# A change to a kernel

A Trainium2 kernel in raw Bass. Each change is traced through the code before it is run; then its result is given, and at the end why.

## The inputs

The reference program's inputs, by name, type and shape:

~~~text
x: float32 [2048, 256]
adj: float32 [2048, 2048]
L0_gnn_Wq: float32 [256, 2048]
L0_gnn_Wk: float32 [256, 2048]
L0_gnn_Wv: float32 [256, 2048]
L0_gnn_Wout: float32 [2048, 256]
L1_gnn_W1: float32 [256, 64]
L1_gnn_W2: float32 [64, 64]
L1_gnn_W3: float32 [256, 64]
L1_gnn_U1: float32 [2, 256, 256]
L1_gnn_U2: float32 [2, 256, 256]
L1_gnn_U3: float32 [2, 256, 256]
L1_gnn_gamma: float32 [256]
L1_gnn_beta: float32 [256]
L2_gnn_W: float32 [256, 256]
L2_gnn_b: float32 [256]
L3_gnn_weight: float32 [256, 256]
~~~

## The kernel

This version passes the check below. Parts that the changes do not touch are left out, as marked.

~~~python
from contextlib import ExitStack
import concourse.bass as bass
from concourse import mybir
F32 = mybir.dt.float32
F16 = mybir.dt.float16
BF16 = mybir.dt.bfloat16
I32 = mybir.dt.int32
U32 = mybir.dt.uint32
ALU = mybir.AluOpType
ACT = mybir.ActivationFunctionType
X = mybir.AxisListType.X
ABSMAX = bass.bass_isa.ReduceOp.absmax
ds = bass.ds
P = 128
N, D, HEADS = 2048, 256, 8
T = N // P
KC = D // P
CH = N // (N // HEADS)
ROWS = N // HEADS
BANK = 512
# ... lines 21 to 23 left out
P_SCALE = 32768.0
VW_SCALE = 2.0 ** -7
LN_EPS = 1e-5
A_SCALE = 64.0
# ... lines 28 to 34 stand in the diff
        self.engine, self.sem, self.base, self.n = engine, sem, base, 0
    def __call__(self, ins):
        self.note(ins)
        self.wait()
    def wait(self):
        self.engine.wait_ge(self.sem, self.base + self.n)
# ... lines 41 to 54 left out
def build(nc, a, out):
    g = ExitStack()
    def sb(stack, name, shape, dt=F32):
        return stack.enter_context(nc.sbuf_tensor(name, shape, dt))
    def ps(stack, name, shape, dt=F32):
        return stack.enter_context(nc.psum_tensor(name, shape, dt))
    with g:
        def phase(run, *args, **kwargs):
            own = []
            def sem(name):
                own.append(nc.alloc_semaphore(name))
                return own[-1]
            run(nc, sb, ps, sem, *args, **kwargs)
            nc.clear_and_free_semaphores(own)
# ... lines 69 to 74 stand in the diff
        winv = sb(g, "winv", [P, 4])
        sc = sb(g, "sc", [P, 8])
        halfp = sb(g, "halfp", [P, T])
        deg = sb(g, "deg", [P, 2, T])
        with ExitStack() as c:
            WH = [sb(c, f"w{n}_hi", [P, KC, N], F16) for n in "qkv"]
            WL = [sb(c, f"w{n}_lo", [P, KC, N], F16) for n in "qkv"]
            hT_hi = sb(c, "hT_hi", [P, KC, N], F16)
            hT_lo = sb(c, "hT_lo", [P, KC, N], F16)
            phase(setup, a, bias_d, acc, ident, am, winv, sc, halfp, WH, WL, hT_hi, hT_lo)
            phase(adjacency, a["adj"], bias_d, at_d, sc, ident, deg)
            phase(attend, a["L0_gnn_Wout"], bias_d, acc, ident, winv, sc, WH, WL, hT_hi, hT_lo)
        scales = sb(g, "scales", [P, 4, T])
        ident16 = sb(g, "ident16", [P, P], BF16)
# ... lines 89 to 134 stand in the diff
        phase(finish, acc, out)
def setup(nc, sb, ps, sem, a, bias_d, acc, ident, am, winv, sc, halfp, WH, WL, hT_hi, hT_lo):
    w_loaded, x_loaded, rest_loaded = sem("w_loaded"), sem("x_loaded"), sem("rest_loaded")
    dve, pool = sem("setup_dve"), sem("setup_pool")
    extremes, largest, powers, w_hi, stats_done = sem("extremes"), sem("largest"), sem("powers"), sem("w_hi"), sem("stats_done")
    rstd_done, centred, rectified, h_tp, h_hi, h_lo = (sem(s) for s in ("rstd_done", "centred", "rectified", "h_tp", "h_hi", "h_lo"))
# ... lines 141 to 149 left out
        block = nc.Block()
# ... lines 151 to 226 left out
            def _(pe):
                pe.wait_ge(ident_made, 1)
                pe.wait_ge(rectified, T)
                for b in range(2 * T // 4):
                    k, t0 = b % KC, b // KC * 4
                    if b >= 2:
                        pe.wait_ge(h_lo, b - 1)
                    for t in range(4):
                        last = nc.tensor.transpose(tp[b % 2][:, t * P:(t + 1) * P], hx[:, t0 + t, k * P:(k + 1) * P], ident[:, :])
                    last.then_inc(h_tp, 1)
def adjacency(nc, sb, ps, sem, adj, bias_d, at_d, sc, ident, deg):
    loaded = [sem(f"adj_loaded{q}") for q in range(2)]
    (doubled, made, dve, tposed, hi_done, lo_done, out_free) = (
        sem("adj_" + s) for s in ("doubled", "made", "dve", "tposed", "hi", "lo", "out_free"))
    stored = [sem(f"bias_stored{q}") for q in range(2)]
    at_stored = [sem(f"at_stored{q}") for q in range(2)]
    rows = adj.rearrange("(q p c) m -> c q p m", q=2, p=P, c=CH)
    with ExitStack() as c:
        A = [sb(c, f"adj_rows{q}", [P, N]) for q in range(2)]
        W = [sb(c, f"adj_twice{q}", [P, N]) for q in range(2)]
# ... lines 247 to 251 left out
        TP = [ps(c, f"adj_tp{n}", [P, BANK]) for n in range(4)]
        FREE = 2
        block = nc.Block()
# ... lines 255 to 337 left out
def attend(nc, sb, ps, sem, wout, bias_d, acc, ident, winv, sc, WH, WL, hT_hi, hT_lo):
    (wo_loaded, wo_hi_s, wo_lo_s, proj, proj_hi, bank_free, scores, logits_read, bias_loaded, maxed, exped, tposed,
     pt_hi, pt_free, av_done, av_free, chain) = (sem("att_" + s) for s in (
        "wo_loaded", "wo_hi", "wo_lo", "proj", "proj_hi", "bank_free", "scores", "logits_read", "bias_loaded", "maxed",
        "exped", "tposed", "pt_hi", "pt_free", "av_done", "av_free", "chain"))
# ... lines 343 to 346 left out
    with ExitStack() as c:
        VT = [sb(c, f"qvT_{n}", [P, KC, N], F16) for n in ("hi", "lo")]
        KT = [sb(c, f"kT_{n}", [P, KC, N], F16) for n in ("hi", "lo")]
        VW = [sb(c, f"vw_{n}", [P, T, D], F16) for n in ("hi", "lo")]
        WO = [sb(c, f"wo_{n}", [P, KC, D], F16) for n in ("hi", "lo")]
# ... lines 352 to 354 left out
        PT = [sb(c, f"pT_{n}", [P, T, P], F16) for n in ("hi", "lo")]
# ... lines 356 to 358 left out
        TP = [ps(c, f"tp{n}", [P, BANK]) for n in range(2)]
        AV = [ps(c, f"av{n}", [P, D]) for n in range(2)]
        bank = [L[b // 2][:, b % 2 * BANK:(b % 2 + 1) * BANK] for b in range(4)]
# ... lines 362 to 368 left out
        block = nc.Block()
        with block:
            @block.sync
            def _(sp):
                with sp.Fori(0, HEADS) as h:
                    sp.wait_ge(wo_lo_s, h + 1)
                    sp.dma_start(wo_st[:, :, :], wo_rows[ds(h, 1), :, :, :].rearrange("a p k d -> p (a k) d")).then_inc(wo_loaded, 16)
                    with sp.Fori(0, T // 2) as j:
                        for par in range(2):
                            i = 16 * h + 2 * j + par
                            sp.wait_ge(logits_read, 2 * i + 2)
                            sp.dma_start(B[par][:, :], bias_d[ds(2 * j + par, 1), :, :].rearrange("a p m -> p (a m)")).then_inc(bias_par[par], 16)
# ... lines 381 to 497 left out
            def _(v):
# ... lines 499 to 547 left out
                with v.Fori(0, HEADS) as h:
# ... lines 549 to 563 left out
                    with v.Fori(0, T // 2 - 1) as j:
                        link = Chain(v, chain, h * (5 * T) + 2 + j * 10)
                        item(16 * h + 2 * j, 2 * j, 0, True, link)
                        item(16 * h + 2 * j + 1, 2 * j + 1, 1, True, link)
# ... lines 568 to 580 stand in the diff
            @block.sync
            def _(sp):
                sp.dma_start(row[:, 0:D], a["L1_gnn_gamma"].rearrange("(a d) -> a d", a=1)).then_inc(loaded, 16)
                sp.dma_start(row[:, D:2 * D], a["L1_gnn_beta"].rearrange("(a d) -> a d", a=1)).then_inc(loaded, 16)
# ... lines 585 to 594 stand in the diff
                link(nc.vector.memset(ones[:, :], 1.0))
# ... lines 596 to 601 stand in the diff
                                               op0=ALU.add, op1=ALU.add).then_inc(bases, 1)
# ... lines 603 to 608 stand in the diff
            def _(pl):
                pl.wait_ge(bases, 1)
# ... lines 611 to 622 stand in the diff
        row, ones = sb(c, "l2_b_row", [1, D]), sb(c, "l2_ones", [1, P])
        tp, bc = ps(c, "l2_tp", [P, BANK]), ps(c, "l2_bc", [P, D])
        block = nc.Block()
        with block:
# ... lines 627 to 638 stand in the diff
                        nc.tensor.transpose(tp[:, k * D + o * P:k * D + (o + 1) * P], w0[:, o, k * P:(k + 1) * P], ident[:, :])
                nc.tensor.matmul(bc[:, :], ones[:, :], row[:, :], start=True, stop=True).then_inc(turned, 1)
            @block.vector
            def _(v):
                nc.vector.memset(ones[:, :], 1.0).then_inc(one, 1)
# ... lines 644 to 655 stand in the diff
                normalize_stats(nc, v, link, src, stats, mv)
# ... lines 657 to 662 stand in the diff
                        ins.then_inc(centred, 1)
                    else:
                        link(ins)
                        link(nc.vector.tensor_tensor(dst[:, t, :], dst[:, t, :], gb[:, 0, :], ALU.mult))
                        link(nc.vector.tensor_tensor(dst[:, t, :], dst[:, t, :], gb[:, 1, :], ALU.add))
                        nc.vector.tensor_tensor(add[:, t, :], add[:, t, :], dst[:, t, :], ALU.add).then_inc(centred, 1)
            @block.gpsimd
            def _(pl):
                pl.wait_ge(stats_done, 1)
                nc.gpsimd.tensor_tensor(rstd[:, :], rstd[:, :], halfp[:, :], ALU.pow).then_inc(rstd_done, 1)
            @block.scalar
            def _(s):
                if gb is None:
                    for t in range(T):
                        s.wait_ge(centred, t + 1)
                        nc.scalar.activation(dst[:, t, :], dst[:, t, :], ACT.Relu, scale=scale).then_inc(pool, 1)
def split_rows(nc, sb, ps, sem, name, src, parts, scale, row_scale=None):
    scaled, dve, cut = (sem(f"{name}_{s}") for s in ("scaled", "dve", "cut"))
    with ExitStack() as c:
        rest = sb(c, name + "_rest", [P, T, D])
        block = nc.Block()
        with block:
            @block.scalar
            def _(s):
                for t in range(T):
                    nc.scalar.activation(rest[:, t, :], src[:, t, :], ACT.Copy,
                                         scale=scale if row_scale is None else row_scale[:, t:t + 1]).then_inc(scaled, 1)
            @block.vector
            def _(v):
                link = Chain(v, dve)
                for t in range(T):
                    v.wait_ge(scaled, t + 1)
                    for n, part in enumerate(parts):
                        link(nc.vector.tensor_copy(part[:, t, :], rest[:, t, :]))
                        if n < len(parts) - 1:
                            link(nc.vector.tensor_tensor(rest[:, t, :], rest[:, t, :], part[:, t, :], ALU.subtract))
def add_row(nc, sb, ps, sem, name, acc, row):
    added = sem(name + "_added")
    block = nc.Block()
    with block:
        @block.vector
        def _(v):
# ... lines 705 to 721 stand in the diff
                        pe.wait_ge(done, t - 1)
                    for k in range(KC):
# ... lines 724 to 730 stand in the diff
                        w1, w2, w3, QT, KT = logits
                        for n, w in ((0, w1), (1, w3)):
                            for k in range(KC):
                                last = nc.tensor.matmul(QK[b][:, n * P:(n + 1) * P], w[:, k, :], xT[b][:, k * P:(k + 1) * P],
# ... lines 735 to 740 left out
            def _(s):
                for t in range(T):
                    b = t % 2
                    s.wait_ge(tp_s, t + 1)
                    nc.scalar.activation(xT[b][:, :], TP[b][:, :], ACT.Copy).then_inc(xt_s, 1)
                    if logits:
                        s.wait_ge(q_s, t + 1)
                        nc.scalar.activation(qs[b][:, :], QK[b][:, 0:P], ACT.Copy).then_inc(qc_s, 1)
# ... lines 749 to 763 left out
def diffuse(nc, sb, ps, sem, name, at_d, ident, ident16, target, jobs, relu=False):
    at_loaded = [sem(f"{name}_at_loaded{n}") for n in range(2)]
    prod, xs_s, tp_s, xt_s, u_s, u_free, dve = (sem(f"{name}_{s}") for s in (
        "product", "scaled", "turned", "xt", "weighted", "free", "dve"))
    R = sum(len(j[2]) for j in jobs)
    J = len(jobs)
    results = [(n, r) for n, j in enumerate(jobs) for r in j[2]]
    with ExitStack() as c:
        AT = [sb(c, f"{name}_at{n}", [P, 2, T, P], F16) for n in range(2)]
        xs = [sb(c, f"{name}_xs{n}", [P, D]) for n in range(2)]
        rest = sb(c, f"{name}_rest", [P, D])
        xT = [sb(c, f"{name}_xT{n}", [P, D]) for n in range(2)]
        rsc = sb(c, f"{name}_row_scales", [P, 2, T])
        PR = [[ps(c, f"{name}_pr{n}_{m}", [P, D]) for m in range(2)] for n in range(J)]
        TP = [ps(c, f"{name}_tp{n}", [P, D]) for n in range(2)]
        UP = [ps(c, f"{name}_up{n}", [P, D]) for n in range(2)]
        block = nc.Block()
        with block:
            @block.sync
            def _(sp):
                with sp.Fori(0, T // 2) as j:
                    for b in range(2):
                        sp.wait_ge(xs_s, R * (2 * j + b) + R)
                        sp.dma_start(AT[b][:, :, :, :].rearrange("p x m n -> p (x m n)"),
                                     at_d[ds(2 * j + b, 1), :, :].rearrange("a p m -> p (a m)")).then_inc(at_loaded[b], 16)
# ... lines 789 to 862 left out
            def _(v):
# ... lines 864 to 900 left out
                with v.Fori(0, T // 2 - 1) as j:
# ... lines 902 to 904 left out
                    add(2 * j + 1, 1, link)
                    cut(2 * j + 2, 0, link)
                    assert link.n == 2 * per
                link = Chain(v, dve, head + per + per * (T - 2))
# ... lines 909 to 941 stand in the diff
                        pe.wait_ge(exped, i)
                    for b in range(4):
                        last = nc.tensor.matmul(L[:, b * BANK:(b + 1) * BANK], QT[:, i * P:(i + 1) * P], KT[:, b * BANK:(b + 1) * BANK],
                                                start=True, stop=True)
                    last.then_inc(scores, 1)
                def multiply(g, k):
                    i = G * g + k
                    pe.wait_ge(masked_s, i + 1)
                    for q in range(4):
                        if 4 * i + q >= 2:
                            pe.wait_ge(lo_s, 4 * i + q - 1)
# ... lines 953 to 979 stand in the diff
                    if g >= 2:
                        s.wait_ge(prod_s, G * (g - 2) + k + 1)
                    nc.scalar.activation(e[:, g % 2, k, :], L[:, :], ACT.Exp, bias=nmax[:, i:i + 1], scale=1.0,
                                         accum_out=Z[:, i:i + 1]).then_inc(exped, 1)
                def halves(g, k):
                    i = G * g + k
                    for q in range(4):
                        s.wait_ge(tp_s, 4 * i + q + 1)
                        nc.scalar.activation(PT[0][:, 4 * q:4 * q + 4, :].rearrange("p a b -> p (a b)"), TP[q % 2][:, :], ACT.Copy,
                                             scale=P_SCALE).then_inc(hi_s, 1)
                        stage = staging[q % 2]
                        if 4 * i + q >= 2:
# ... lines 992 to 998 stand in the diff
                    for k in range(G):
                        if g:
# ... lines 1001 to 1015 stand in the diff
                def link(ins):
                    v.drain()
                def peak(g, k):
                    i = G * g + k
                    v.wait_ge(scores, i + 1)
# ... lines 1021 to 1061 stand in the diff
                    v.wait_ge(exped, G * g + G)
                    link(nc.vector.tensor_scalar(target, Z[:, G * g:G * g + G], P_NUC, None, ALU.mult))
# ... lines 1064 to 1097 stand in the diff
                    peak(0, k)
                for g in range(GROUPS):
                    search(g)
def finish(nc, sb, ps, sem, acc, out):
    stored = sem("out_stored")
    block = nc.Block()
    with block:
        @block.sync
        def _(sp):
            for q in range(2):
                sp.dma_start(nodes(out)[:, :, q, :], acc[:, :, :].rearrange("p (c q) d -> p c q d", q=2)[:, :, q, :]).then_inc(stored, 16)
            sp.wait_ge(stored, 32)
_INS = ["x", "adj", "L0_gnn_Wq", "L0_gnn_Wk", "L0_gnn_Wv", "L0_gnn_Wout", "L1_gnn_W1", "L1_gnn_W2", "L1_gnn_W3", "L1_gnn_U1",
        "L1_gnn_U2", "L1_gnn_U3", "L1_gnn_gamma", "L1_gnn_beta", "L2_gnn_W", "L2_gnn_b", "L3_gnn_weight"]
def kernel(**inputs):
# ... lines 1113 to 1118 left out
    for name in _INS:
        a = _np.ascontiguousarray(inputs[name])
        arrays[f"in_{name}_dram"] = a
        args[name] = nc.dram_tensor(f"in_{name}_dram", a.shape, _mybir.dt.from_np(a.dtype), kind="ExternalInput").ap()
# ... lines 1123 to 1126 left out
~~~

## The check

Each version is built for the chip and then run in the instruction-level simulator with its race detector on. The run must end, and the outputs must be finite and agree with the reference within bounds. A version can fail by a data race, a semaphore race, a deadlock, NaN or inf, wrong values, a read of memory that it has not written, or a refusal by the build. The simulator fills memory that was never written with NaN and refuses most reads of bytes that still belong to an earlier tile.

## Change 1, to the kernel above

~~~diff
--- before.py
+++ after.py
@@ -28,7 +28,8 @@
 X_SCALE = 1024.0
 P_NUC = 0.9
 G = 4
-BISECTIONS = 9
+CUTS = "bbiibiib"
+CLIP = 0.25
 BW = N + 8
 class Chain:
     def __init__(self, engine, sem, base=0):
@@ -69,6 +70,7 @@
             nc.all_engine_barrier()
         bias_d = nc.dram_tensor("bias_scratch", (T, P, BW), F32, kind="Internal").ap()
         at_d = nc.dram_tensor("adjT_scratch", (T, P, 2 * N), F16, kind="Internal").ap()
+        x_d = nc.dram_tensor("x_scratch", (P, T, D), F32, kind="Internal").ap()
         acc = sb(g, "acc", [P, T, D])
         ident = sb(g, "ident", [P, P])
         am = sb(g, "am", [P, 4])
@@ -89,46 +91,37 @@
         with ExitStack() as c:
             w1, w3 = sb(c, "w1", [P, KC, 64]), sb(c, "w3", [P, KC, 64])
             w2 = sb(c, "w2", [64, 64])
-            U = [sb(c, f"u{n}", [P, 2, KC, D]) for n in range(3)]
             gb = sb(c, "gamma_beta", [P, 2, D])
             Y = sb(c, "y", [P, T, D])
-            phase(prepare, a, deg, scales, ident, ident16, halfp, w1, w2, w3, U, gb)
+            XA = acc
+            phase(prepare, a, deg, scales, ident, ident16, halfp, w1, w2, w3, gb, sc, acc, x_d)
             phase(normalize, "l1", acc, Y, halfp, 1.0)
             with ExitStack() as c1:
                 Xp = [sb(c1, f"x_{n}", [P, T, D], F16) for n in ("hi", "lo")]
                 Xf = [sb(c1, f"xf_{n}", [P, T, D], F16) for n in ("hi", "lo")]
-                Xb = [sb(c1, f"xb_{n}", [P, T, D], BF16) for n in range(3)]
-                phase(split_rows, "l1x", Y, Xp, X_SCALE)
-                phase(diffuse, "s1", at_d, ident, ident16, Y, [
-                    (Xp, X_SCALE, [(scales[:, 0, :], Xf, X_SCALE, U[0][:, 0, :, :]),
-                                   (scales[:, 1, :], Xb, 1.0, U[1][:, 0, :, :])])])
-                phase(diffuse, "s2", at_d, ident, ident16, Y, [
-                    (Xf, X_SCALE, [(scales[:, 0, :], None, 1.0, U[0][:, 1, :, :])]),
-                    (Xb, 1.0, [(scales[:, 1, :], None, 1.0, U[1][:, 1, :, :])])])
-            with ExitStack() as c1:
-                XA = sb(c1, "xa", [P, T, D])
-                Xp = [sb(c1, f"xa_{n}", [P, T, D], F16) for n in ("hi", "lo")]
+                Xb = [sb(c1, f"xb_{n}", [P, T, D], F16) for n in ("hi", "lo")]
                 QT, KT = sb(c1, "logit_q", [64, N]), sb(c1, "logit_k", [64, N])
-                phase(normalize, "l1a", acc, XA, halfp, 1.0)
                 for step in range(2):
-                    phase(split_rows, f"xa{step}", XA, Xp, X_SCALE)
-                    phase(features, f"qk{step}", XA, ident, [], (w1, w2, w3, QT, KT))
-                    phase(nucleus, f"nuc{step}", QT, KT, Xp, XA, ident)
-                    phase(features, f"u3{step}", XA, ident, [(U[2][:, step, :, :], Y)], None)
-            phase(normalize, "l1out", Y, Y, halfp, None, gb, acc)
+                    X_ = (Y, XA)[step]
+                    phase(split_rows, f"xa{step}", X_, Xp, X_SCALE)
+                    phase(features, f"qk{step}", X_, ident, [], (w1, w2, w3, QT, KT))
+                    phase(nucleus, f"nuc{step}", QT, KT, Xp, XA, ident,
+                          (a["L1_gnn_U1"][step], a["L1_gnn_U2"][step], at_d, scales, ident16, Y, sc, Xp, Xf, Xb, step))
+                    phase(features, f"u3{step}", XA, ident, [(a["L1_gnn_U3"][step], Y)], None)
+            phase(normalize, "l1out", Y, Y, halfp, None, gb, acc, x_d)
         with ExitStack() as c:
             H = sb(c, "h", [P, T, D])
             Hp = [sb(c, f"h_{n}", [P, T, D], BF16) for n in range(3)]
-            wT, w = sb(c, "l2_wT", [P, KC, D]), sb(c, "l3_w", [P, KC, D])
+            wT = sb(c, "l2_wT", [P, KC, D])
             bb = sb(c, "l2_bias", [P, D])
-            phase(last_weights, a, ident, wT, w, bb)
+            phase(last_weights, a, ident, wT, bb)
             phase(normalize, "l2", acc, H, halfp, 1.0)
             phase(split_rows, "l2h", H, Hp, 1.0, scales[:, 2, :])
             phase(diffuse, "l2d", at_d, ident, None, acc, [
                 (Hp, 1.0, [(scales[:, 2, :], None, 1.0, wT[:, :, :])])])
             phase(add_row, "l2b", acc, bb)
             phase(normalize, "l3", acc, H, halfp, 1.0)
-            phase(features, "l3w", H, ident, [(w[:, :, :], None)], None)
+            phase(features, "l3w", H, ident, [(a["L3_gnn_weight"], None)], None)
             phase(split_rows, "l3h", H, Hp, 1.0, scales[:, 3, :])
             phase(diffuse, "l3d", at_d, ident, ident16, acc, [
                 (Hp, 1.0, [(scales[:, 3, :], None, 1.0, None)])], relu=True)
@@ -568,13 +561,15 @@
                     link = Chain(v, chain, h * (5 * T) + 2 + (T // 2 - 1) * 10)
                     item(16 * h + T - 2, T - 2, 0, True, link)
                     item(16 * h + T - 1, T - 1, 1, False, link)
-def prepare(nc, sb, ps, sem, a, deg, scales, ident, ident16, halfp, w1, w2, w3, U, gb):
-    loaded, dve, bases, powed, vec_done, spread = (sem("prep_" + s) for s in ("loaded", "dve", "bases", "powed", "vec", "spread"))
+def prepare(nc, sb, ps, sem, a, deg, scales, ident, ident16, halfp, w1, w2, w3, gb, sc, acc, x_d):
+    loaded, stored, dve, bases, powed, vec_done, spread, ratios, largest = (sem("prep_" + s) for s in (
+        "loaded", "stored", "dve", "bases", "powed", "vec", "spread", "ratios", "largest"))
     with ExitStack() as c:
         row = sb(c, "gamma_beta_row", [1, 2 * D])
         ones = sb(c, "ones_row", [1, P])
         base = sb(c, "deg_base", [P, 2, T])
         zero = sb(c, "deg_zero", [P, T])
+        ratio, top = sb(c, "deg_ratio", [P, T]), sb(c, "deg_ratio_top", [P, 2])
         bc = ps(c, "gamma_beta_ps", [P, 2 * D])
         block = nc.Block()
         with block:
@@ -585,10 +580,9 @@
                 sp.dma_start(w1[:, :, :], a["L1_gnn_W1"].rearrange("(k p) n -> p k n", p=P)).then_inc(loaded, 16)
                 sp.dma_start(w3[:, :, :], a["L1_gnn_W3"].rearrange("(k p) n -> p k n", p=P)).then_inc(loaded, 16)
                 sp.dma_start(w2[:, :], a["L1_gnn_W2"]).then_inc(loaded, 16)
-                for n in range(3):
-                    for s in range(2):
-                        sp.dma_start(U[n][:, s, :, :], a[f"L1_gnn_U{n + 1}"][s].rearrange("(k p) d -> p k d", p=P)).then_inc(loaded, 16)
-                sp.wait_ge(loaded, 16 * 11)
+                sp.dma_start(x_d, acc[:, :, :]).then_inc(stored, 16)
+                sp.wait_ge(loaded, 16 * 5)
+                sp.wait_ge(stored, 16)
             @block.vector
             def _(v):
                 link = Chain(v, dve)
@@ -596,6 +590,9 @@
                 link(nc.vector.tensor_scalar(ident16[:, :], ident[:, :], A_SCALE, None, ALU.mult))
                 link(nc.vector.tensor_scalar(scales[:, 0:2, :], deg[:, :, :], 1.0, 1e-12, ALU.add, ALU.max))
                 link(nc.vector.reciprocal(scales[:, 0:2, :], scales[:, 0:2, :]))
+                link(nc.vector.scalar_tensor_tensor(out=ratio[:, :], in0=deg[:, 0, :], scalar=1.0, in1=scales[:, 1, :],
+                                                    op0=ALU.add, op1=ALU.mult))
+                nc.vector.tensor_reduce(top[:, 0:1], ratio[:, :], X, ALU.max).then_inc(ratios, 1)
                 link(nc.vector.tensor_scalar(base[:, 0, :], deg[:, 0, :], 1e-8, None, ALU.add))
                 link(nc.vector.tensor_scalar(zero[:, :], deg[:, 0, :], 1.0, 0.0, ALU.add, ALU.is_equal))
                 nc.vector.scalar_tensor_tensor(out=base[:, 1, :], in0=deg[:, 0, :], scalar=1.0, in1=zero[:, :],
@@ -603,6 +600,10 @@
                 v.wait_ge(powed, 1)
                 link(nc.vector.tensor_scalar(zero[:, :], zero[:, :], -1.0, 1.0, ALU.mult, ALU.add))
                 nc.vector.tensor_tensor(scales[:, 3, :], scales[:, 3, :], zero[:, :], ALU.mult).then_inc(vec_done, 1)
+                v.wait_ge(largest, 1)
+                link(nc.vector.tensor_scalar(top[:, 1:2].bitcast(U32), top[:, 1:2].bitcast(U32), 0x7F800000, None, ALU.bitwise_and))
+                link(nc.vector.tensor_scalar(sc[:, 7:8], top[:, 1:2], 1.0 / X_SCALE, None, ALU.mult))
+                nc.vector.reciprocal(sc[:, 6:7], sc[:, 7:8]).then_inc(vec_done, 1)
                 v.wait_ge(spread, 1)
                 nc.vector.tensor_copy(gb[:, :, :].rearrange("p a d -> p (a d)"), bc[:, :]).then_inc(vec_done, 1)
             @block.gpsimd
@@ -611,12 +612,14 @@
                 for n in range(2):
                     last = nc.gpsimd.tensor_tensor(scales[:, 2 + n, :], base[:, n, :], halfp[:, :], ALU.pow)
                 last.then_inc(powed, 1)
+                pl.wait_ge(ratios, 1)
+                nc.gpsimd.partition_all_reduce(top[:, 1:2], top[:, 0:1], P, ABSMAX).then_inc(largest, 1)
             @block.tensor
             def _(pe):
-                pe.wait_ge(loaded, 16 * 11)
+                pe.wait_ge(loaded, 16 * 5)
                 pe.wait_ge(dve, 1)
                 nc.tensor.matmul(bc[:, :], ones[:, :], row[:, :], start=True, stop=True).then_inc(spread, 1)
-def last_weights(nc, sb, ps, sem, a, ident, wT, w, bb):
+def last_weights(nc, sb, ps, sem, a, ident, wT, bb):
     loaded, turned, copied, one = (sem("lastw_" + s) for s in ("loaded", "turned", "copied", "one"))
     with ExitStack() as c:
         w0 = sb(c, "l2_w", [P, KC, D])
@@ -627,12 +630,11 @@
             @block.sync
             def _(sp):
                 sp.dma_start(w0[:, :, :], a["L2_gnn_W"].rearrange("(k p) n -> p k n", p=P)).then_inc(loaded, 16)
-                sp.dma_start(w[:, :, :], a["L3_gnn_weight"].rearrange("(k p) n -> p k n", p=P)).then_inc(loaded, 16)
                 sp.dma_start(row[:, :], a["L2_gnn_b"].rearrange("(a d) -> a d", a=1)).then_inc(loaded, 16)
-                sp.wait_ge(loaded, 48)
+                sp.wait_ge(loaded, 32)
             @block.tensor
             def _(pe):
-                pe.wait_ge(loaded, 48)
+                pe.wait_ge(loaded, 32)
                 pe.wait_ge(one, 1)
                 for k in range(KC):
                     for o in range(KC):
@@ -644,12 +646,17 @@
                 v.wait_ge(turned, 1)
                 nc.vector.tensor_copy(wT[:, :, :].rearrange("p k d -> p (k d)"), tp[:, :]).then_inc(copied, 1)
                 nc.vector.tensor_copy(bb[:, :], bc[:, :]).then_inc(copied, 1)
-def normalize(nc, sb, ps, sem, name, src, dst, halfp, scale, gb=None, add=None):
-    stats_done, rstd_done, dve, centred, pool = (sem(f"{name}_{s}") for s in ("stats_done", "rstd_done", "dve", "centred", "pool"))
+def normalize(nc, sb, ps, sem, name, src, dst, halfp, scale, gb=None, add=None, stored=None):
+    stats_done, rstd_done, dve, centred, pool, loaded = (
+        sem(f"{name}_{s}") for s in ("stats_done", "rstd_done", "dve", "centred", "pool", "loaded"))
     with ExitStack() as c:
         stats, mv, rstd = sb(c, name + "_stats", [P, T, 6]), sb(c, name + "_mv", [P, T, 2]), sb(c, name + "_rstd", [P, T])
         block = nc.Block()
         with block:
+            if stored is not None:
+                @block.sync
+                def _(sp):
+                    sp.dma_start(add[:, :, :], stored).then_inc(loaded, 16)
             @block.vector
             def _(v):
                 link = Chain(v, dve)
@@ -657,6 +664,8 @@
                 link(nc.vector.tensor_scalar(rstd[:, :], mv[:, :, 1], LN_EPS, None, ALU.add))
                 nc.vector.tensor_copy(stats[:, :, 0], mv[:, :, 0]).then_inc(stats_done, 1)
                 v.wait_ge(rstd_done, 1)
+                if stored is not None:
+                    v.wait_ge(loaded, 16)
                 for t in range(T):
                     ins = nc.vector.tensor_scalar(dst[:, t, :], src[:, t, :], mv[:, t, 0:1], rstd[:, t:t + 1], ALU.subtract, ALU.mult)
                     if gb is None:
@@ -705,17 +714,25 @@
             for t in range(T):
                 nc.vector.tensor_tensor(acc[:, t, :], acc[:, t, :], row[:, :], ALU.add).then_inc(added, 1)
 def features(nc, sb, ps, sem, name, src, ident, products, logits):
-    tp_s, xt_s, u_s, done, q_s, qc_s = (sem(f"{name}_{s}") for s in ("turned", "xt", "product", "free", "q", "q_copied"))
+    tp_s, xt_s, u_s, done, q_s, qc_s, w_loaded = (
+        sem(f"{name}_{s}") for s in ("turned", "xt", "product", "free", "q", "q_copied", "w_loaded"))
     with ExitStack() as c:
         xT = [sb(c, f"{name}_xT{n}", [P, D]) for n in range(2)]
         qs = [sb(c, f"{name}_q{n}", [64, P]) for n in range(2)]
         TP = [ps(c, f"{name}_tp{n}", [P, D]) for n in range(2)]
         U = [ps(c, f"{name}_u{n}", [P, D]) for n in range(2)]
         QK = [ps(c, f"{name}_qk{n}", [64, 3 * P]) for n in range(2)]
+        W = [sb(c, f"{name}_w{n}", [P, KC, D]) for n in range(len(products))]
         block = nc.Block()
         with block:
+            @block.sync
+            def _(sp):
+                for (w, _), to in zip(products, W):
+                    sp.dma_start(to[:, :, :], w.rearrange("(k p) d -> p k d", p=P)).then_inc(w_loaded, 16)
             @block.tensor
             def _(pe):
+                if products:
+                    pe.wait_ge(w_loaded, 16 * len(products))
                 for t in range(T):
                     b = t % 2
                     if t >= 2:
@@ -724,7 +741,7 @@
                         last = nc.tensor.transpose(TP[b][:, k * P:(k + 1) * P], src[:, t, k * P:(k + 1) * P], ident[:, :])
                     last.then_inc(tp_s, 1)
                     pe.wait_ge(xt_s, t + 1)
-                    for w, _ in products:
+                    for w in W:
                         for k in range(KC):
                             last = nc.tensor.matmul(U[b][:, :], xT[b][:, k * P:(k + 1) * P], w[:, k, :], start=(k == 0), stop=(k == 1))
                     if logits:
@@ -909,33 +926,83 @@
                 add(T - 2, 0, link)
                 cut(T - 1, 1, link)
                 add(T - 1, 1, link)
-def nucleus(nc, sb, ps, sem, name, QT, KT, parts, out, ident):
-    (scores, l_free, peaked, exped, masked_s, e_free, tp_s, hi_s, lo_s, prod_s, out_s, chain, q_s, dve0) = (
+def nucleus(nc, sb, ps, sem, name, QT, KT, parts, out, ident, diffusion):
+    u1, u2, at_d, scales, ident16, y, sc, Xp, Xf, Xb, step = diffusion
+    jobs = [(Xp, 2)] if step == 0 else [(Xf, 1), (Xb, 1)]
+    (u_loaded, hi_loaded, lo_loaded, s_prod, rsc_s, xs_s, s_tp, s_xt, weighted, us_s, cut_s, added, pchain) = (
+        sem(f"{name}_{s}") for s in ("u_loaded", "at_hi", "at_lo", "s_product", "row_scales", "xs", "xs_turned", "xs_T",
+                                     "weighted", "us", "cut", "added", "pool_chain"))
+    (scores, l_free, peaked, exped, masked_s, e_free, tp_s, hi_s, lo_s, prod_s, out_s, dve0) = (
         sem(f"{name}_{s}") for s in ("scores", "l_free", "peaked", "exped", "masked", "e_free", "turned", "hi", "lo", "product",
-                                     "out", "chain", "q", "dve0"))
+                                     "out", "dve0"))
     GROUPS = T // G
     with ExitStack() as c:
         e = sb(c, name + "_e", [P, 2, G, N])
         junk = sb(c, name + "_junk", [P, N])
+        void = junk[:, :].bitcast(BF16).rearrange("p (a n) -> p a n", a=2)
         PT = [sb(c, f"{name}_pT{n}", [P, T, P], F16) for n in ("hi", "lo")]
         staging = [sb(c, f"{name}_stage{n}", [P, BANK]) for n in range(2)]
         nmax, Z = sb(c, name + "_nmax", [P, T]), sb(c, name + "_Z", [P, T])
         rs = sb(c, name + "_rs", [P, T])
-        S = sb(c, name + "_small", [P, 16, G])
+        S = sb(c, name + "_small", [P, 18, G])
         top, kept = sb(c, name + "_top", [P, G, 8]), sb(c, name + "_kept", [P, G, 8])
         pre = sb(c, name + "_prefix", [P, G, 8])
         one = sb(c, name + "_one", [P, 8])
         und, undT = sb(c, name + "_und", [P, 32]), sb(c, name + "_undT", [P, 32])
         cell = sb(c, name + "_cell", [1, 8])
         flag = sb(c, name + "_flag", [1, 8], I32)
+        U = sb(c, name + "_u", [P, 2, KC, D])
+        AH, AL = sb(c, name + "_at_hi", [P, T, P], F16), sb(c, name + "_at_lo", [P, T, P], F16)
+        rsc = sb(c, name + "_rsc", [P, 2, T])
+        xs, xT = sb(c, name + "_xs", [P, 2, D]), sb(c, name + "_xsT", [P, 2 * D])
+        us = sb(c, name + "_us", [P, D])
+        scaled = sb(c, name + "_scaled", [P, D])
         L = ps(c, name + "_l", [P, N])
         TP = [ps(c, f"{name}_tp{n}", [P, BANK]) for n in range(2)]
-        PR = [ps(c, f"{name}_pr{n}", [P, D]) for n in range(2)]
-        lo, hi, t_, Gt, b_, target, M, R, tie, tstar, done, x_ = (S[:, k, :] for k in range(12))
+        both = ps(c, f"{name}_pr", [P, BANK])
+        PR = [both[:, n * D:(n + 1) * D] for n in range(2)]
+        SP = ps(c, f"{name}_s", [P, BANK])
+        lo, hi, t_, Gt, b_, target, M, R, tie, tstar, done, x_, m_lo, m_hi, short, y_, z_, w_ = (S[:, k, :] for k in range(18))
         block = nc.Block()
         with block:
+            @block.sync
+            def _(sp):
+                for n, u in enumerate((u1, u2)):
+                    sp.dma_start(U[:, n, :, :], u.rearrange("(k p) d -> p k d", p=P)).then_inc(u_loaded, 16)
+                for t in range(T):
+                    if t:
+                        sp.wait_ge(s_prod, len(jobs) * t)
+                    sp.dma_start(AH[:, :, :].rearrange("p m n -> p (m n)"), at_d[t, :, 0:N]).then_inc(hi_loaded, 16)
+                    sp.dma_start(AL[:, :, :].rearrange("p m n -> p (m n)"), at_d[t, :, N:2 * N]).then_inc(lo_loaded, 16)
             @block.tensor
             def _(pe):
+                def diffuse_tile(t):
+                    pe.wait_ge(hi_loaded, 16 * t + 16)
+                    pe.wait_ge(lo_loaded, 16 * t + 16)
+                    if t:
+                        pe.wait_ge(us_s, t)
+                    for n, (rows, _) in enumerate(jobs):
+                        o = SP[:, n * D:(n + 1) * D]
+                        for x, A_ in enumerate((AH, AL)):
+                            for m in range(T):
+                                for y_part in rows[:2 - x]:
+                                    nc.tensor.matmul(o, A_[:, m, :], y_part[:, m, :], start=(m == x == 0 and y_part is rows[0]), stop=False)
+                        for part in rows:
+                            last = nc.tensor.matmul(o, ident16[:, :], part[:, t, :], start=False, stop=(part is rows[1]))
+                        last.then_inc(s_prod, 1)
+                    pe.wait_ge(xs_s, 2 * t + 2)
+                    for r in range(2):
+                        for k in range(KC):
+                            last = nc.tensor.transpose(TP[0][:, r * D + k * P:r * D + (k + 1) * P], xs[:, r, k * P:(k + 1) * P], ident[:, :])
+                    last.then_inc(s_tp, 1)
+                    pe.wait_ge(s_xt, t + 1)
+                    if t == 0:
+                        pe.wait_ge(u_loaded, 32)
+                    for r in range(2):
+                        for k in range(KC):
+                            last = nc.tensor.matmul(SP[:, 0:D], xT[:, r * D + k * P:r * D + (k + 1) * P], U[:, r, k, :],
+                                                    start=(r == k == 0), stop=(r == k == 1))
+                    last.then_inc(weighted, 1)
                 def logits(g, k):
                     i = G * g + k
                     if i:
@@ -953,27 +1020,43 @@
                         for m in range(4):
                             last = nc.tensor.transpose(TP[q % 2][:, m * P:(m + 1) * P], e[:, g % 2, k, (4 * q + m) * P:(4 * q + m + 1) * P], ident[:, :])
                         last.then_inc(tp_s, 1)
-                    if i >= 2:
-                        pe.wait_ge(out_s, i - 1)
+                    if i:
+                        pe.wait_ge(out_s, i)
                     for q in range(4):
                         pe.wait_ge(lo_s, 4 * i + q + 1)
                         for m in range(4 * q, 4 * q + 4):
                             for x, y in ((0, 0), (0, 1), (1, 0)):
-                                last = nc.tensor.matmul(PR[k % 2][:, :], PT[x][:, m, :], parts[y][:, m, :],
+                                last = nc.tensor.matmul(PR[k % 2], PT[x][:, m, :], parts[y][:, m, :],
                                                         start=(m == 0 and x == y == 0), stop=(m == T - 1 and x == 1))
                     last.then_inc(prod_s, 1)
                 for k in range(G):
                     logits(0, k)
                 for g in range(GROUPS):
                     for k in range(G):
+                        if g + 1 < GROUPS:
+                            logits(g + 1, k)
                         if g:
                             multiply(g - 1, k)
-                        if g + 1 < GROUPS:
-                            logits(g + 1, k)
+                        diffuse_tile(G * g + k)
                 for k in range(G):
                     multiply(GROUPS - 1, k)
             @block.scalar
             def _(s):
+                def results(t):
+                    if t == 0:
+                        s.wait_ge(rsc_s, 2)
+                    if t and step == 0:
+                        s.wait_ge(cut_s, t)
+                    s.wait_ge(s_prod, len(jobs) * (t + 1))
+                    for r in range(2):
+                        n = r if step else 0
+                        nc.scalar.activation(xs[:, r, :], SP[:, n * D:(n + 1) * D], ACT.Copy, scale=rsc[:, r, t:t + 1]).then_inc(xs_s, 1)
+                    s.wait_ge(s_tp, t + 1)
+                    nc.scalar.activation(xT[:, :], TP[0][:, :], ACT.Copy).then_inc(s_xt, 1)
+                    s.wait_ge(weighted, t + 1)
+                    if t:
+                        s.wait_ge(added, t)
+                    nc.scalar.activation(us[:, :], SP[:, 0:D], ACT.Copy).then_inc(us_s, 1)
                 def exp(g, k):
                     i = G * g + k
                     s.wait_ge(peaked, i + 1)
@@ -992,7 +1075,7 @@
                             s.wait_ge(lo_s, 4 * i + q - 1)
                         nc.scalar.activation(stage[:, :], TP[q % 2][:, :], ACT.Copy, scale=P_SCALE).then_inc(hi_s, 1)
                     s.wait_ge(prod_s, i + 1)
-                    nc.scalar.activation(out[:, i, :], PR[k % 2][:, :], ACT.Copy, scale=rs[:, i:i + 1]).then_inc(out_s, 1)
+                    nc.scalar.activation(out[:, i, :], PR[k % 2], ACT.Copy, scale=rs[:, i:i + 1]).then_inc(out_s, 1)
                 for k in range(G):
                     exp(0, k)
                 for g in range(GROUPS):
@@ -1001,15 +1084,37 @@
                             halves(g - 1, k)
                         if g + 1 < GROUPS:
                             exp(g + 1, k)
+                        results(G * g + k)
                 for k in range(G):
                     halves(GROUPS - 1, k)
             @block.gpsimd
             def _(pl):
-                for i in range(T):
+                def lows(i):
                     for q in range(4):
                         pl.wait_ge(hi_s, 2 * (4 * i + q + 1))
                         nc.gpsimd.tensor_tensor(PT[1][:, 4 * q:4 * q + 4, :].rearrange("p a b -> p (a b)"), staging[q % 2][:, :],
                                                 PT[0][:, 4 * q:4 * q + 4, :].rearrange("p a b -> p (a b)"), ALU.subtract).then_inc(lo_s, 1)
+                def cut_and_add(t, link):
+                    pl.wait_ge(xs_s, 2 * t + 2)
+                    if step == 0:
+                        for r, (hi_part, lo_part) in enumerate((Xf, Xb)):
+                            link(nc.gpsimd.tensor_scalar(scaled[:, :], xs[:, r, :], X_SCALE if r == 0 else sc[:, 6:7], None, ALU.mult))
+                            link(nc.gpsimd.tensor_copy(hi_part[:, t, :], scaled[:, :]))
+                            nc.gpsimd.tensor_tensor(lo_part[:, t, :], scaled[:, :], hi_part[:, t, :], ALU.subtract).then_inc(link.sem if r == 0 else cut_s, 1)
+                            if r == 0:
+                                link.n += 1
+                                link.wait()
+                            else:
+                                pl.wait_ge(cut_s, t + 1)
+                    pl.wait_ge(us_s, t + 1)
+                    nc.gpsimd.tensor_tensor(y[:, t, :], y[:, t, :], us[:, :], ALU.add).then_inc(added, 1)
+                link = Chain(pl, pchain)
+                for t in range(T):
+                    if t >= G:
+                        lows(t - G)
+                    cut_and_add(t, link)
+                for k in range(G):
+                    lows(T - G + k)
             @block.vector
             def _(v):
                 left = v.alloc_register(name + "_left")
@@ -1021,41 +1126,67 @@
                     nc.vector.tensor_reduce(nmax[:, i:i + 1], L[:, :], X, ALU.max).then_inc(dve0, 1)
                     v.wait_ge(dve0, i + 1)
                     nc.vector.tensor_scalar(nmax[:, i:i + 1], nmax[:, i:i + 1], -1.0, None, ALU.mult).then_inc(peaked, 1)
-                def mass(g, compare, bound, to, out_row=None):
+                def mass(g, compare, bound, to):
                     for k in range(G):
-                        dst = e[:, g % 2, k, :] if out_row == "e" else junk[:, :]
-                        link(nc.vector.scalar_tensor_tensor(out=dst, in0=e[:, g % 2, k, :], scalar=bound[:, k:k + 1],
-                                                            in1=e[:, g % 2, k, :], op0=compare, op1=ALU.mult, accum_out=to[:, k:k + 1]))
+                        nc.vector.scalar_tensor_tensor(out=void[:, k % 2, :], in0=e[:, g % 2, k, :], scalar=bound[:, k:k + 1],
+                                                       in1=e[:, g % 2, k, :], op0=compare, op1=ALU.mult, accum_out=to[:, k:k + 1])
+                        if k % 2:
+                            v.drain()
+                def together(*instructions):
+                    v.drain()
+                def evaluate(g):
+                    mass(g, ALU.is_gt, t_, Gt)
+                    together(nc.vector.tensor_tensor(b_, Gt, target, ALU.is_ge),
+                             nc.vector.tensor_tensor(short, Gt, target, ALU.is_lt))
+                    together(nc.vector.tensor_tensor(x_, b_, t_, ALU.mult),
+                             nc.vector.scalar_tensor_tensor(out=y_, in0=b_, scalar=4.0, in1=t_, op0=ALU.mult, op1=ALU.add),
+                             nc.vector.tensor_tensor(z_, short, Gt, ALU.mult),
+                             nc.vector.scalar_tensor_tensor(out=w_, in0=short, scalar=4.0 * N, in1=Gt, op0=ALU.mult, op1=ALU.add))
+                    together(nc.vector.tensor_tensor(lo, lo, x_, ALU.max),
+                             nc.vector.tensor_tensor(hi, hi, y_, ALU.min),
+                             nc.vector.tensor_tensor(m_hi, m_hi, z_, ALU.max),
+                             nc.vector.tensor_tensor(m_lo, m_lo, w_, ALU.min))
                 def bisect(g):
                     link(nc.vector.tensor_tensor(x_.bitcast(I32), lo.bitcast(I32), hi.bitcast(I32), ALU.add))
                     link(nc.vector.tensor_scalar(t_.bitcast(I32), x_.bitcast(I32), 0.5, None, ALU.mult))
-                    mass(g, ALU.is_gt, t_, Gt)
-                    link(nc.vector.tensor_tensor(b_, Gt, target, ALU.is_ge))
-                    link(nc.vector.tensor_tensor(x_, b_, t_, ALU.mult))
-                    link(nc.vector.tensor_tensor(lo, lo, x_, ALU.max))
-                    link(nc.vector.scalar_tensor_tensor(out=x_, in0=b_, scalar=4.0, in1=t_, op0=ALU.mult, op1=ALU.add))
+                    evaluate(g)
+                def interpolate(g):
+                    together(nc.vector.tensor_tensor(x_, m_lo, m_hi, ALU.subtract),
+                             nc.vector.tensor_tensor(y_, m_lo, target, ALU.subtract),
+                             nc.vector.tensor_tensor(z_, hi.bitcast(I32), lo.bitcast(I32), ALU.subtract))
+                    link(nc.vector.reciprocal(x_, x_))
+                    link(nc.vector.tensor_tensor(x_, x_, y_, ALU.mult))
+                    link(nc.vector.tensor_scalar(x_, x_, CLIP, 1.0 - CLIP, ALU.max, ALU.min))
+                    link(nc.vector.tensor_tensor(x_, x_, z_, ALU.mult))
+                    link(nc.vector.tensor_tensor(t_.bitcast(I32), x_, lo.bitcast(I32), ALU.add))
+                    evaluate(g)
+                def ties(g):
+                    link(nc.vector.tensor_copy(x_, top[:, :, 7]))
+                    mass(g, ALU.is_ge, x_, Gt)
+                    together(nc.vector.tensor_tensor(b_, Gt, target, ALU.is_ge),
+                             nc.vector.tensor_scalar(x_, x_, 1.0 - 2.0 ** -23, None, ALU.mult))
+                    together(nc.vector.tensor_tensor(tie, tie, b_, ALU.max),
+                             nc.vector.scalar_tensor_tensor(out=x_, in0=b_, scalar=4.0, in1=x_, op0=ALU.mult, op1=ALU.add))
                     link(nc.vector.tensor_tensor(hi, hi, x_, ALU.min))
                 def look(g):
                     for k in range(G):
                         link(nc.vector.scalar_tensor_tensor(out=junk[:, :], in0=e[:, g % 2, k, :], scalar=hi[:, k:k + 1],
                                                             in1=e[:, g % 2, k, :], op0=ALU.is_le, op1=ALU.mult, accum_out=M[:, k:k + 1]))
                         link(nc.vector.max(top[:, k, :], junk[:, :]))
-                        link(nc.vector.tensor_tensor_scan(pre[:, k, :], top[:, k, :], one[:, :], 0.0, ALU.add, ALU.mult))
-                    link(nc.vector.tensor_tensor(R, target, Z[:, G * g:G * g + G], ALU.subtract))
-                    link(nc.vector.tensor_tensor(R, R, M, ALU.add))
-                    link(nc.vector.tensor_copy(kept[:, :, 0], top[:, :, 0]))
-                    for k in range(G):
-                        link(nc.vector.tensor_scalar(kept[:, k, 1:8], pre[:, k, 0:7], R[:, k:k + 1], 4.0, ALU.is_ge, ALU.mult))
-                    link(nc.vector.tensor_tensor(kept[:, :, 1:8], kept[:, :, 1:8], top[:, :, 1:8], ALU.add))
+                    together(*[nc.vector.tensor_tensor_scan(pre[:, k, :], top[:, k, :], one[:, :], 0.0, ALU.add, ALU.mult) for k in range(G)],
+                             nc.vector.tensor_tensor(x_, target, Z[:, G * g:G * g + G], ALU.subtract),
+                             nc.vector.tensor_copy(kept[:, :, 0], top[:, :, 0]))
+                    link(nc.vector.tensor_tensor(R, x_, M, ALU.add))
+                    together(*[nc.vector.tensor_scalar(kept[:, k, 1:8], pre[:, k, 0:7], R[:, k:k + 1], 4.0, ALU.is_ge, ALU.mult) for k in range(G)],
+                             nc.vector.tensor_tensor(done, pre[:, :, 7], R, ALU.is_ge))
+                    together(nc.vector.tensor_tensor(kept[:, :, 1:8], kept[:, :, 1:8], top[:, :, 1:8], ALU.add),
+                             nc.vector.tensor_tensor(done, done, tie, ALU.max))
                     link(nc.vector.tensor_reduce(tstar, kept[:, :, :], X, ALU.min))
-                    link(nc.vector.tensor_tensor(done, pre[:, :, 7], R, ALU.is_ge))
-                    link(nc.vector.tensor_tensor(done, done, tie, ALU.max))
                     link(nc.vector.tensor_reduce(und[:, 0:1], done, X, ALU.min))
                     link(nc.vector.tensor_scalar(und[:, 0:1], und[:, 0:1], -1.0, 1.0, ALU.mult, ALU.add))
                     link(nc.vector.transpose(undT[:, :], und[:, :]))
                     link(nc.vector.tensor_reduce(und[:, 0:1], undT[:, :], X, ALU.max))
-                    for q in range(4):
-                        link(nc.vector.tensor_copy(cell[0:1, q:q + 1], und[32 * q:32 * q + 1, 0:1]))
+                    together(*[nc.vector.tensor_copy(cell[0:1, q:q + 1], und[32 * q:32 * q + 1, 0:1]) for q in range(4)])
                     link(nc.vector.tensor_reduce(cell[0:1, 4:5], cell[0:1, 0:4], X, ALU.max))
                     link(nc.vector.tensor_copy(flag[0:1, 0:1], cell[0:1, 4:5]))
                 def search(g):
@@ -1064,34 +1195,35 @@
                     link(nc.vector.tensor_scalar(lo, Z[:, G * g:G * g + G], (1 - P_NUC) * 0.999 / N, None, ALU.mult))
                     link(nc.vector.memset(hi, 1.001))
                     link(nc.vector.memset(tie, 0.0))
-                    for k in range(G):
-                        bisect(g)
-                        if k >= 0 and g + 1 < GROUPS:
-                            peak(g + 1, k)
-                    with v.Fori(G, BISECTIONS):
-                        bisect(g)
+                    link(nc.vector.tensor_copy(m_lo, Z[:, G * g:G * g + G]))
+                    link(nc.vector.memset(m_hi, 0.0))
+                    for n, cut in enumerate(CUTS):
+                        (bisect if cut == "b" else interpolate)(g)
+                        if n % 2 and g + 1 < GROUPS:
+                            peak(g + 1, n // 2)
                     look(g)
                     v.reg_load(left, flag[0:1, 0:1])
+                    with v.If(v.snap(left) > 0):
+                        ties(g)
+                        look(g)
+                        v.reg_load(left, flag[0:1, 0:1])
                     with v.While(lambda: v.snap(left) > 0):
-                        v_8 = top[:, :, 7]
-                        link(nc.vector.tensor_copy(x_, v_8))
-                        mass(g, ALU.is_ge, x_, Gt)
-                        link(nc.vector.tensor_tensor(b_, Gt, target, ALU.is_ge))
-                        link(nc.vector.tensor_tensor(tie, tie, b_, ALU.max))
-                        link(nc.vector.tensor_scalar(x_, x_, 1.0 - 2.0 ** -23, None, ALU.mult))
-                        link(nc.vector.scalar_tensor_tensor(out=x_, in0=b_, scalar=4.0, in1=x_, op0=ALU.mult, op1=ALU.add))
-                        link(nc.vector.tensor_tensor(hi, hi, x_, ALU.min))
+                        ties(g)
                         bisect(g)
                         look(g)
                         v.reg_load(left, flag[0:1, 0:1])
                     for k in range(G):
                         i = G * g + k
-                        link(nc.vector.scalar_tensor_tensor(out=e[:, g % 2, k, :], in0=e[:, g % 2, k, :], scalar=tstar[:, k:k + 1],
-                                                            in1=e[:, g % 2, k, :], op0=ALU.is_ge, op1=ALU.mult, accum_out=rs[:, i:i + 1]))
+                        nc.vector.scalar_tensor_tensor(out=e[:, g % 2, k, :], in0=e[:, g % 2, k, :], scalar=tstar[:, k:k + 1],
+                                                       in1=e[:, g % 2, k, :], op0=ALU.is_ge, op1=ALU.mult, accum_out=rs[:, i:i + 1])
+                    v.drain()
                     link(nc.vector.reciprocal(rs[:, G * g:G * g + G], rs[:, G * g:G * g + G]))
                     nc.vector.tensor_scalar(rs[:, G * g:G * g + G], rs[:, G * g:G * g + G], 1.0 / (P_SCALE * X_SCALE), None,
                                             ALU.mult).then_inc(masked_s, G)
                     v.wait_ge(masked_s, G * g + G)
+                nc.vector.tensor_scalar(rsc[:, 0, :], scales[:, 0, :], 1.0 / (X_SCALE * A_SCALE), None, ALU.mult).then_inc(rsc_s, 1)
+                nc.vector.tensor_scalar(rsc[:, 1, :], scales[:, 1, :], 1.0 / (X_SCALE * A_SCALE) if step == 0 else sc[:, 7:8],
+                                        1.0 if step == 0 else 1.0 / A_SCALE, ALU.mult, ALU.mult).then_inc(rsc_s, 1)
                 link(nc.vector.memset(one[:, :], 1.0))
                 link(nc.vector.memset(und[:, :], 0.0))
                 for k in range(G):
~~~

### Trace

1. Hunks in order.
- Constants: `CUTS`, `CLIP` replace `BISECTIONS`.
- `build`: DRAM `x_d`; `XA = acc`; the `s1`/`s2` diffusions are dropped; `Xb` becomes two F16 parts; U weights leave the outer scope.
- `prepare`: `ratio`, `top`, `sc[:, 6:8]`, semaphores `ratios`, `largest`, `stored`.
- `last_weights`: one DMA less.
- `normalize`: reloads `add` from DRAM on `loaded`.
- `features`: loads weights into `W` on `w_loaded`.
- `nucleus`: SBUF `U, AH, AL, rsc, xs, xT, us, scaled`; PSUM `both`, `SP`; thirteen semaphores; the diffusion runs on SP, PE, ACT and Pool; the search is regrouped with `together`.

2. Does the reuse of `acc` lose the residual? `sp.dma_start(x_d, acc[:, :, :])` in `prepare` is closed by `sp.wait_ge(stored, 16)`. Nobody writes `acc` until nucleus 0 writes `out`. In `l1out` the DMA refills `acc`, and `v.wait_ge(loaded, 16)` stands before the first `add` access. Step 0 uses `Y`, which is the same normalized activation that `l1a` used to recompute. Nucleus 0 adds into `Y` only after split and features have read it. Step 1 reads `XA`, split before nucleus 1 overwrites it. The data flow agrees.

3. `prepare` counts. Loads are gamma, beta, w1, w3, w2: five, wait 80. `ratio` is linked before the reduce. Pool waits `ratios` 1, DVE waits `largest` 1 before touching `top[:, 1:2]`, and `sc[:, 7:8]` is linked before the reciprocal. Pool reads `base` only after `bases`, and `zero` is rewritten only after `powed`. `last_weights` has two loads, wait 32. `features` has one product, wait 16; with no products the list and the wait are both empty.

4. Scale of the second chain. `sc7 = 2^e / 1024`, `sc6 = 1024 / 2^e`, with 2^e the power of two below the largest ratio. Pool stores `xs * sc6`; the reader multiplies by `scales * sc7 / A_SCALE`. These cancel. The values stay under twice 1024 times the activation bound; a layer-normed row of 256 cannot exceed 16, giving 32768, inside fp16.

5. SBUF at nucleus, bytes per partition. Globals: 16384+512+16+16+32+64+128+256+256 = 17664. Scope: 1024+256+2048+16384 = 19712. `Xp, Xf, Xb`, `QT, KT`: 3*16384+16384 = 65536. Nucleus: `e` 65536, `junk` 8192, `PT` 8192, `staging` 4096, small tiles 1216, `U` 4096, `AH`/`AL` 8192, `rsc` 128, `xs` 2048, `xT` 2048, `us` 1024, `scaled` 1024 = 105792. Total 208704. The Trainium skill's SBUF page gives about 208 KiB usable; about 4,100 bytes remain, more than rounding of the few small tiles takes.

6. PSUM: `L` 4 banks, `TP` 2, `both` 1, `SP` 1, so 8 of 8. Each matmul output stays in one bank.

7. Bank `both` holds both `PR` halves. Can PE write one half while ACT reads the other? `pe.wait_ge(out_s, i)` before the products of tile i needs ACT's copy of tile i-1. For i=1 it waits for 1, for i=15 for 15. No overlap.

8. Bank `SP`. At t=0 PE fills the job outputs. ACT waits `s_prod` at `len(jobs)*(t+1)`, so in step 1 it reads after both jobs. Does job 1's start flag hurt job 0? The Trainium skill's PSUM page says that it clears bits over the bank, not data; job 0 has finished, so its sum stays. PE waits `xs_s` 2t+2 before reusing `SP[:, 0:D]`, and at t+1 waits `us_s` t+1. Middle trip t=7: waits 7, then 16. Last t=15: 15, then 32. The start condition is true once per job, on x=0, m=0, `rows[0]`.

9. `TP[0]` is shared with `multiply`. `multiply` ends after waiting `lo_s` 4i+4, and Pool's `lows` needs both ACT copies of each quarter through `hi_s`, so ACT has left `TP[0]`. The diffusion transposes then write, and PE waits `s_xt` before any later transpose.

10. Reused small buffers. `xs`: in step 0 ACT waits `cut_s` t, and it waited `s_tp` for PE. `xT`: ACT waited `weighted`. `us`: ACT waits `added` t. `AH`/`AL`: SP waits `s_prod` at `len(jobs)*t`, and PE's matmuls complete in order per the skill. Each of `hi_loaded` and `lo_loaded` has one DMA in flight, since reload t+1 follows PE's wait for 16t+16. `u_loaded` is awaited at its full 32. In Pool, r=0 ends with `link.n += 1` and a wait, r=1 with `cut_s` t+1, so `scaled` is not overwritten early.

11. Deadlock. At g=0, k=0: PE issues logits(1,0), which needs `exped` 4 from the prologue, then diffuse_tile(0). ACT runs exp(1,0), which waits for DVE's peak(1,0) in search(0); that needs only those scores. Then `results(0)` serves PE, and Pool serves tile 0. At g=1, k=0: logits(2,0), multiply(0,0), diffuse 4; ACT: halves(0,0), exp(2,0), results 4; Pool: lows(0), tile 4. logits(2,1) needs `exped` 9, from exp(2,0), which precedes results 4. At g=3 logits and exp drop out together; the epilogue pairs multiply, halves and lows for tiles 12 to 15. Peaks come at n = 1, 3, 5, 7, giving k 0 to 3. No cycle.

12. `e` reuse: exp(g+1,k) waits `prod_s` 4(g-1)+k+1, so multiply(g-1,k) is done, after DVE's mask.

13. DVE groups. `together` drains after its arguments were issued; does any group hold a dependency? In `evaluate`: (`b_`, `short`), (`x_`, `y_`, `z_`, `w_`), (`lo`, `hi`, `m_hi`, `m_lo`) each read only earlier results. In `look`, `R` comes after `x_`, `kept` and `done` after `R`. In `ties`, `b_` reads `Gt` while `x_` scales itself. `mass` alternates halves of `void` and drains each pair: 2 x 2048 bf16 fill `junk` exactly. The last mask group drains before the reciprocal.

14. Values. When `Gt >= target`, `m_lo` takes `Gt`; otherwise `m_hi` does. Start is `m_lo = Z`, `m_hi = 0`, so `m_lo - m_hi` stays positive and no inf arises. The fraction is clipped to 0.25..0.75 of the integer gap, so `t_` stays inside. Is one cut fewer a risk? `look` proves the cut with `done`, and the If and While refine leftovers, so for the values the count is no risk. Whether a bf16 `out` touches the fp32 `accum_out`, or meets a builder check, the Trainium skill does not say; the accumulator target itself is fp32, and the engine computes in fp32.

15. Operands. Pool touches only SBUF, among it `xs`, `us`, `scaled`, `y`, parts. ACT reads PSUM and writes SBUF. F16 against the BF16 `ident16` is the pairing `Xp` already used with its only 16-bit identity.

16. Weighing: no fault found. The riskiest new access is ACT's read of `SP` and `TP[0]` amid PE writes; `pe.wait_ge(us_s, t)` and `pe.wait_ge(s_xt, t + 1)` close it. Residual risk sits in the bf16 `void` output and the narrow SBUF margin. The forecast is a pass.

Verdict before the run: it passes the check (chance of passing: 80 in 100).

### Result

The version passed the check.

## Why change 1 passed

A near version failed with a data race:

~~~text
PsumBankConflict: PSUM bank conflict (core 0): Activation READ(nuc1_s) and the earlier PE WRITE(nuc1_s) both use PSUM bank 7, partitions 0-31, and nothing orders them: the earlier instruction is PE instruction #17049 and engine Activation is only synchronized with PE instructions through #16999.
Prior Instruction I-9902 :  PE Matmult out=[dt.float32@nuc1_s_set+256:[[512, 128], [1, 256]]] in=[dt.float16@xb_lo_set:[[4096, 128], [1, 256]], dt.bfloat16@ident16_set:[[128, 128], [1, 128]]] start_tensor_calc=False stop_tensor_calc=True tile_size=(128, 128) tile_position=(0, 0)  update:S[nuc1_s_product]++1
[cut]
~~~

From that version to this one:

~~~diff
--- before.py
+++ after.py
@@ -1021,6 +1021,6 @@
                             last = nc.tensor.transpose(TP[q % 2][:, m * P:(m + 1) * P], e[:, g % 2, k, (4 * q + m) * P:(4 * q + m + 1) * P], ident[:, :])
                         last.then_inc(tp_s, 1)
-                    if i >= 2:
-                        pe.wait_ge(out_s, i - 1)
+                    if i:
+                        pe.wait_ge(out_s, i)
                     for q in range(4):
                         pe.wait_ge(lo_s, 4 * i + q + 1)
@@ -1048,6 +1048,6 @@
                     if t and step == 0:
                         s.wait_ge(cut_s, t)
+                    s.wait_ge(s_prod, len(jobs) * (t + 1))
                     for r in range(2):
-                        s.wait_ge(s_prod, len(jobs) * t + (r + 1 if step else 1))
                         n = r if step else 0
                         nc.scalar.activation(xs[:, r, :], SP[:, n * D:(n + 1) * D], ACT.Copy, scale=rsc[:, r, t:t + 1]).then_inc(xs_s, 1)
~~~

The change is most exposed in step 1, where `jobs` has two entries and both outputs, `SP[:, 0:D]` and `SP[:, D:2*D]`, lie in one PSUM bank. The passing version has Activation execute `s.wait_ge(s_prod, len(jobs) * (t + 1))` before either read. It therefore waits for 2t+2, and both accumulations have finished. PE then waits for `xs_s` 2t+2 before writing the weighted product there, and for `us_s` t+1 before the next tile.

The near version waited for `len(jobs) * t + (r + 1 if step else 1)`. For r=0 that is 2t+1, so only job 0 was complete. The read of columns 0 to 255 could meet job 1's writes to columns 256 to 511. The message names this pair: Activation READ of `nuc1_s` and PE WRITE at `nuc1_s_set+256`, bank 7. The gap from #16999 to #17049 is 50 instructions, exactly one job: 32 high-part, 16 low-part and 2 identity matmuls.

The deciding rule is in the Trainium skill's PSUM page, and the message applies it: two engines must not access one bank and quadrant together, even at disjoint columns. By that page the near version would risk a collision error and wrong data on trn2 (not run). In step 0 there is one job, and both formulas give t+1.

The trace in hindsight. The forecast was right. Step 8 decided it: the wait of `len(jobs)*(t+1)` makes Activation read after both jobs.
Step 16 is false in "`pe.wait_ge(us_s, t)` and `pe.wait_ge(s_xt, t + 1)` close it". For the `SP` read during job 1, the closing line is `s.wait_ge(s_prod, len(jobs) * (t + 1))`, value 2t+2 in step 1; the near version failed with the other two lines unchanged.
Step 13 is false in "`kept` and `done` after `R`" for `kept[:, :, 0]`, copied before `R`; only columns 1 to 7 need `R`.
The SBUF sum recounts to 208704 bytes, leaving about 4,100. The pass settles the doubts on space and on the bf16 `void` output for this build and simulator only.

To carry over. When outputs of several accumulation jobs are packed into one PSUM bank, check that another engine's first read waits for the last job writing in that bank and quadrant, or that each later job there waits for that read; waiting merely for the job whose columns it reads is not enough.
